# A change to a kernel

A Trainium2 kernel in raw Bass. Each change is traced through the code before it is run; then its result is given, and at the end why.

## The inputs

From the reference program:

~~~python
kernel_name = 'mk_conv_preact_d2_conv_nchw64_r2_781dd5'
~~~

The reference program's inputs, by name, type and shape:

~~~text
x: float32 [8, 32, 128, 128]
L0_conv_w_x_r: float32 [32, 32, 16]
L0_conv_w_x_i: float32 [32, 32, 16]
L0_conv_w_y_r: float32 [32, 32, 16]
L0_conv_w_y_i: float32 [32, 32, 16]
L0_conv_mix_w: float32 [32, 32]
L0_conv_mix_b: float32 [32]
L1_conv_w_om: float32 [27, 32, 3, 3]
L1_conv_b_om: float32 [27]
L1_conv_weight: float32 [32, 32, 3, 3]
L1_conv_bias: float32 [32]
~~~

## The kernel

This version passes the check below. Parts that the changes do not touch are left out, as marked.

~~~python
import itertools
import concourse.bass as bass
from concourse import mybir
from contextlib import ExitStack
fp32 = mybir.dt.float32
fp16 = mybir.dt.float16
i32 = mybir.dt.int32
u32 = mybir.dt.uint32
ALU = mybir.AluOpType
ACT = mybir.ActivationFunctionType
AX = mybir.AxisListType
C = 32
H = W = 128
IPG = 4
P = IPG * C
HW = H * W
MODES = 16
KS = 3
TAPS = KS * KS
REACH = 2
NSH = 2 * REACH + 1
TILE_R, TILE_C = 2, 4
WIN_R, WIN_C = TILE_R + 2 * REACH, TILE_C + KS - 1 + 2 * REACH
REG = WIN_R * WIN_C
HALF = P // 2
TOP, LEFT = 3, 4
PADR = TOP + H + TOP
PADC = LEFT + W + LEFT
NT = W // TILE_C
NTP = NT // 2
NPAIR = H // TILE_R
NSET = NPAIR + 1
PX = TILE_R * W
OMC = 3 * TAPS
OMG = IPG * C
SQ = NSH * NSH
BLK = 32
QUADS = P // BLK
ROWS = KS * TILE_R
PB = ROWS * IPG
ROUNDS = KS
RPX = PB * BLK
EPX = PB * NTP
SLOT = IPG * NTP
TAPC = KS * TILE_C * ROWS
VROW = NT * KS * TILE_C
PRE = ROWS // 2
HTP = NTP // 2
VGROUPS = [(0, 6), (6, 11), (11, 16)]
NG = len(VGROUPS)
PLACES = ((1, 0), (0, 0), (0, 1), (0, 2), (1, 2), (1, 1))
FILLS = ((0, 1, 4), (1, 4, 6), (1, 0, 1))
RING = 4
TCH = 4
TPC = NTP // TCH
BN_EPS = 1e-5
XCH = 512
NXC = HW // XCH
RPC = XCH // W
LOADS = 8
XHR = 8
def build(nc, g_count, x, wxr, wxi, wyr, wyi, mixt, mixb, womt, bom, wct, biasc,
          dft, inv, ident_d, perm, sel, cols, gtab, out):
    ctx = ExitStack()
    with ctx:
        def sb(name, shape, dt=fp32):
            return ctx.enter_context(nc.sbuf_tensor(name, shape, dt))
        def pb(name, shape, dt=fp32):
            return ctx.enter_context(nc.psum_tensor(name, shape, dt))
        def sem(name):
            return ctx.enter_context(nc.semaphore(name))
        x1_d = nc.dram_tensor("x1_scratch", (g_count * P, HW), fp32, kind="Internal").ap()
        xh_d = nc.dram_tensor("xh_scratch", (g_count * P, PADR * PADC), fp32, kind="Internal").ap()
        xt_d = nc.dram_tensor("xt_scratch", (g_count * IPG * HW, C), fp32, kind="Internal").ap()
        AW = SLOT * TAPC
        VW = ROWS * VROW
        UW = 2 * KS * PB * NSH
        OMW = IPG * TILE_R * PADC
# ... lines 79 to 81 left out
        X = [big[:, g * HW:(g + 1) * HW] for g in range(g_count)]
        A = areas[0].rearrange("p (n k) -> p n k", n=SLOT)
        VS = areas[1].rearrange("p (m k x) -> p m k x", m=ROWS, k=KS)
        XT = areas[2]
        PT = areas[3].rearrange("p (s n) -> p s n", s=KS)
        U = areas[4]
        HT = areas[5].rearrange("p (f s n) -> p f s n", f=2 * KS, s=RING)
# ... lines 89 to 128 left out
        def take(rows, n, dt=fp32):
            t = big[0:rows, at[0]:at[0] + n]
            at[0] += n
            return t if dt == fp32 else t.bitcast(dt)
        g_row = take(P, W)
        g_rowT = take(P, P)
# ... lines 135 to 157 left out
        g_out = take(C, W)
        pE = pb("pE", [P, QUADS * 512])
        pD = [pE[:, i * 512:(i + 1) * 512] for i in range(2)]
        pH = [pE[:, i * 512:(i + 1) * 512] for i in range(2, 4)]
        pVV = pb("pVV", [P, 2 * 512])
        pV = [pVV[:, i * 512:(i + 1) * 512] for i in range(2)]
        pO = pVV[:, :].rearrange("p (r n) -> p r n", r=2)
        pM = pb("pM", [P, 512])
        pR = pb("pR", [P, 512])
        ident_ld = sem("ident_ld")
        const_ld = sem("const_ld")
        zeroed = sem("zeroed")
        blocks_ld = sem("blocks_ld")
        x_ld = [[sem(f"x_ld{g}_{i}") for i in range(LOADS)] for g in range(g_count)]
        stats_done = sem("stats_done")
        colsum_done = sem("colsum_done")
        aggr = sem("aggr")
        sd_done = sem("sd_done")
        dve_own = sem("dve_own")
# ... lines 177 to 202 left out
        sub_done = sem("sub_done")
        reach_done = sem("reach_done")
        msk_done = sem("msk_done")
        abs_done = sem("abs_done")
        lin_done = sem("lin_done")
        hats_done = sem("hats_done")
        prod_done = sem("prod_done")
        pt_done = sem("pt_done")
        e_done = sem("e_done")
        e_act = sem("e_act")
        e_dve = sem("e_dve")
        strips_done = sem("strips_done")
        t_done = sem("t_done")
        xt_done = sem("xt_done")
        v_done = sem("v_done")
        v_act = sem("v_act")
        v_dve = sem("v_dve")
        conv_done = sem("conv_done")
        conv_read = sem("conv_read")
        out_ready = sem("out_ready")
        reach_col = sem("reach_col")
        reach_row = sem("reach_row")
        flag_set = sem("flag_set")
        g_const = sem("g_const")
        g_row_ld = sem("g_row_ld")
        g_row_T = sem("g_row_T")
# ... lines 229 to 235 left out
        OWN = 31
        NCONST = 9
        NBLOCK = 5 * IPG + KS
        N_XH = H // XHR
        SETS = g_count * NSET
        LOADROWS = H // LOADS
        LOADCH = NXC // LOADS
        def wait(eng, s, v):
            if not (isinstance(v, int) and v <= 0):
                eng.wait_ge(s, v)
        def of_parity(n, g, q, skipped):
            return (n - q) - 2 * sum(1 for k in range(2) if (k * NSET + skipped) % 2 == q and
                                     (k < g or (k == g and skipped == 0)))
        def steps(eng, step, unroll, apart=False):
            def peeled(first, end):
                for N in range(first, end):
                    step(N, N % RING, {k: 0 <= N + k < SETS for k in range(-1, 4)}, lambda n: divmod(n, NSET))
            def looped(first, end, g):
                loops = (end - first) // unroll
                with eng.Fori(0, loops) as j:
                    for u in range(unroll):
                        step(j * unroll + (first + u), (first + u) % RING, {k: True for k in range(-1, 4)},
                             lambda n, g=g: (g, n - g * NSET))
                return first + loops * unroll
            at = -3
            for g in range(g_count if apart else 1):
                peeled(at, g * NSET + (5 if apart else 2))
                at = looped(g * NSET + (5 if apart else 2), ((g + 1) * NSET if apart else SETS) - 3, g)
            peeled(at, SETS + 1)
        def evacuate(gi, h):
            t0, t1 = VGROUPS[gi]
            x0, x1 = (h * NTP + t0) * TILE_C, (h * NTP + t1) * TILE_C
            dst = VS.rearrange("p m k x -> p (m k) x")[:, :, x0:x1]
            return dst, pV[h][:, 0:(t1 - t0) * TAPC].rearrange("p (n x) -> p n x", n=ROWS * KS)
        def expanded(kx, h):
            src = pE[:, h * 1024:(h + 1) * 1024].rearrange("p (a n) -> p a n", a=2)[:, :, 0:EPX]
            dst = A.rearrange("p n (r a m) -> p r a n m", r=ROUNDS, a=QUADS)
            return dst[:, kx, 2 * h:2 * h + 2], src.rearrange("p a (m n) -> p a n m", n=SLOT)
        def tiles_of(q, h, half):
            x = LEFT - KS + (h * NTP + half * HTP) * TILE_C
            w = win[:, q, 0:WIN_R, x:x + WIN_C]
            return bass.AP(w.tensor, w.offset, [w.ap[0], [TILE_C, HTP], [PADC, WIN_R], [1, WIN_C]])
        block = ctx.enter_context(nc.Block())
        @block.sync
        def _(sp):
            def load_images(g):
                xg = x[g * IPG:(g + 1) * IPG].rearrange("b c h w -> (b c) (h w)")
                for i in range(LOADS):
                    lo, hi = i * LOADROWS * W, (i + 1) * LOADROWS * W
                    sp.dma_start(X[g][:, lo:hi], xg[:, lo:hi]).then_inc(x_ld[g][i], 16)
            sp.dma_start(ident[:, :], ident_d).then_inc(ident_ld, 16)
            load_images(0)
            for dst, src in ((dft_s[:, :], dft), (inv_s[:, :], inv),
                             (wsp[:, 0, :], wxr.rearrange("c o f -> c (o f)")),
                             (wsp[:, 1, :], wxi.rearrange("c o f -> c (o f)")),
# ... lines 291 to 293 left out
                             (perm_s[:, :], perm), (sel_s[:, :, :], sel)):
                sp.dma_start(dst, src).then_inc(const_ld, 16)
            for g in range(1, g_count):
                load_images(g)
# ... lines 298 to 328 left out
            def load_window(n, q, place):
                g, local = place(n)
                wait(sp, strips_done, (n - 1) * 2)
                sp.nop(nofuse=True)
                sp.dma_start(win[:, q, 0:WIN_R, :].rearrange("p a b -> p (a b)"),
                             xh_d[g * P:(g + 1) * P, bass.ds(local * (TILE_R * PADC), WIN_R * PADC)]) \
                    .then_inc(win_ld[q], 16)
            def load_rows(n, place):
                g, local = place(n)
                src = local * (TILE_R * PADC)
                wait(sp, om_done, n)
                sp.nop(nofuse=True)
                for ky in range(KS):
                    rows = xh_d[g * P:(g + 1) * P, bass.ds(src + (TOP - 1 + ky) * PADC, TILE_R * PADC)]
                    sp.dma_start(wino[ky * C:(ky + 1) * C, :, :, :].rearrange("c b r x -> c b (r x)"),
                                 rows.rearrange("(b c) n -> c b n", b=IPG)).then_inc(wino_ld, 16)
            def halves_of(t, g, pair, i):
                return t[g * P:(g + 1) * P, bass.ds(pair * PX + i * W, W)].rearrange("(r p) n -> p r n", r=2)
            def step(N, s, on, place):
                q = s % 2
                if on[3]:
                    load_rows(N + 3, place)
                if on[1]:
                    load_window(N + 1, 1 - q, place)
                g, local = place(N)
                if on[0] and not (isinstance(local, int) and local == NPAIR):
                    wait(sp, conv_read, N - 1)
                    sp.nop(nofuse=True)
                    for i in range(TILE_R):
                        sp.dma_start(x1r[i * HALF:(i + 1) * HALF, q, :, :], halves_of(x1_d, g, local, i)) \
                            .then_inc(x1_ld[q], 16)
                g, local = place(N - 1)
                if on[-1] and not (isinstance(local, int) and local == 0):
                    sp.wait_ge(out_ready, N - 1 - g)
                    sp.nop(nofuse=True)
                    for i in range(TILE_R):
                        sp.dma_start(halves_of(out, g, local - 1, i), outs[i * HALF:(i + 1) * HALF, 1 - q, :, :]) \
                            .then_inc(out_st[1 - q], 16)
# ... lines 367 to 402 left out
        def _(pool):
# ... lines 404 to 408 left out
            def product(n, slot, kx):
                if kx == 0:
                    pool.wait_ge(hats_done, n + 1)
                wait(pool, pt_done, (n - 1) * KS + (kx + 1))
                pool.nop(nofuse=True)
                end = slot * PB + PB // 2
                parts = [(end - PB, end, 0)] if slot else [(RING * PB - PB // 2, RING * PB, 0), (0, end, PB // 2)]
                for first, last, at in parts:
                    m = last - first
                    hy = ring[:, kx, first * NSH:last * NSH].rearrange("p (m s o) -> p m s o", s=NSH, o=1)
                    hx = ring[:, KS + kx, first * NSH:last * NSH].rearrange("p (m o s) -> p m o s", s=NSH, o=1)
                    shape = [P, m, NSH, NSH]
                    made = nc.gpsimd.tensor_tensor(
                        prod[:, kx, at:at + m, 0:SQ].rearrange("p m (a b) -> p m a b", a=NSH),
                        hy.to_broadcast(shape), hx.to_broadcast(shape), ALU.mult)
                made.then_inc(prod_done, 1)
            def cut_tiles(n, q, half):
                if half == 0:
                    pool.wait_ge(win_ld[q], (n - q) * 8 + 16)
                wait(pool, t_done, (n - 1) * TCH + 2 * half + 2)
                pool.nop(nofuse=True)
                for h in range(2):
                    last = nc.gpsimd.tensor_copy(
                        strips[:, half * HTP:(half + 1) * HTP, h, 0:REG].rearrange("p t (r x) -> p t r x", r=WIN_R),
                        tiles_of(q, h, half))
                last.then_inc(strips_done, 1)
# ... lines 435 to 438 left out
            def step(N, s, on, place):
                if on[1]:
                    cut_tiles(N + 1, 1 - s % 2, 0)
                    product(N + 1, (s + 1) % RING, 1)
                    product(N + 1, (s + 1) % RING, 2)
                if on[2]:
                    pool.wait_ge(lin_done, N + 3)
                    pool.wait_ge(msk_done, N + 3)
                    pool.nop(nofuse=True)
                    hy = HT[:, 0:KS, (s + 2) % RING, :].rearrange("p f (m k) -> p f m k", k=NSH)
                    m = msk[:, s % 2, :].rearrange("p (f m o) -> p f m o", f=KS, o=1)
                    nc.gpsimd.tensor_tensor(hy, hy, m.to_broadcast([P, KS, PB, NSH]),
                                            ALU.mult).then_inc(hats_done, 1)
                    product(N + 2, (s + 2) % RING, 0)
                if on[1]:
                    cut_tiles(N + 1, 1 - s % 2, 1)
# ... lines 455 to 457 left out
            with pool.If(far > 0):
                pool.wait_ge(g_ready, 1)
                for i in range(images):
                    m = g_sem[i // IPG]
                    at0 = (i % IPG) * H
                    with pool.Fori(0, H) as y:
                        pool.wait_ge(m["idx"], y + (at0 + 1))
                        pool.nop(nofuse=True)
                        for k in range(4 * TAPS):
                            nc.gpsimd.indirect_dma_start(
# ... lines 468 to 470 left out
                        pool.wait_ge(m["valT"], y + (at0 + 1))
                        pool.nop(nofuse=True)
        @block.scalar
        def _(act):
            act.wait_ge(const_ld, 16 * NCONST)
            def deviation(g, n):
                act.wait_ge(aggr, n * g_count + g + 1)
                nc.scalar.activation(col1[:, g, 5 * n:5 * n + 1], mv[:, g, 1:2], ACT.Sqrt,
                                     bias=cols_s[:, 3:4]).then_inc(sd_done, 1)
# ... lines 480 to 482 left out
            def normalize(g, j, q):
                nc.scalar.activation(
                    stg[:, q, :, LEFT:LEFT + W],
                    X[g][:, bass.ds(j * (2 * XHR * W) + q * XHR * W, XHR * W)]
                    .rearrange("p (a b) -> p a b", b=W),
                    ACT.Identity, bias=col1[:, g, 7:8], scale=col1[:, g, 6:7]).then_inc(xh_done, 1)
# ... lines 489 to 495 left out
                    first = 1
                with act.Fori(first, N_XH // 2) as j:
                    for q in range(2):
                        act.wait_ge(xh_st[q], (j + g * (N_XH // 2)) * 16)
                        normalize(g, j, q)
            act.wait_ge(x1_st, 16 * LOADS * g_count)
            act.wait_ge(blocks_ld, 16 * NBLOCK)
            def samples(n, gi):
                act.wait_ge(v_done, n * NG + (gi + 1))
                nc.scalar.activation(*evacuate(gi, 0), ACT.Copy).then_inc(v_act, 1)
            def table(n, kx):
                act.wait_ge(e_done, n * ROUNDS + (kx + 1))
                nc.scalar.activation(*expanded(kx, 0), ACT.Copy).then_inc(e_act, 1)
            def turned(n, k):
                act.wait_ge(t_done, n * TCH + (k + 1))
                nc.scalar.activation(XT[:, k * 512:(k + 1) * 512], pR[:, :], ACT.Copy).then_inc(xt_done, 1)
            def step(N, s, on, place):
                if on[0]:
                    table(N, 0)
                if on[2]:
                    act.wait_ge(sub_done, N + 3)
                    nc.scalar.activation(U, U, ACT.Abs).then_inc(abs_done, 1)
                    act.wait_ge(abs_done, N + 3)
                    wait(act, prod_done, N * KS)
                    nc.scalar.activation(HT[:, :, (s + 2) % RING, :],
                                         U.rearrange("p (f n) -> p f n", f=2 * KS), ACT.Relu,
                                         bias=cols_s[:, 1:2], scale=-1.0).then_inc(lin_done, 1)
                if on[0]:
                    table(N, 1)
                if on[3]:
                    act.wait_ge(om_done, N + 4)
                    nc.scalar.activation(
                        om_s[:, :].rearrange("p (i j t) -> p i j t", i=TILE_R, t=NT),
                        pM[:, 0:PX].rearrange("p (i t j) -> p i j t", i=TILE_R, t=NT),
                        ACT.Identity, bias=bom_s[:, 0:1]).then_inc(om_act, 1)
                if on[0]:
                    table(N, 2)
                    turned(N, 3)
                if on[3]:
                    act.wait_ge(omT_done, N + 4)
                    wait(act, hats_done, N + 2)
                    nc.scalar.activation(msk[:, 1 - s % 2, :], pM[:, 2 * KS * PB:3 * KS * PB],
                                         ACT.Sigmoid).then_inc(msk_done, 1)
                for k in range(TCH):
                    if on[0] and k < NG:
                        samples(N, k)
                    if on[1] and k < TCH - 1:
                        turned(N + 1, k)
            steps(act, step, RING)
            act.wait_ge(flag_set, 1)
            far = act.value_load(flag_i[0:1, 0:1], min_val=0, max_val=1)
            with act.If(far > 0):
                for i in range(images):
                    m = g_sem[i // IPG]
                    at0 = (i % IPG) * H
                    with act.Fori(0, H) as y:
                        act.wait_ge(m["own"], y * OWN + (at0 * OWN + 1))
                        nc.scalar.activation(g_mask, g_om[:, 2 * TAPS:OMC], ACT.Sigmoid).then_inc(m["act"], 1)
        @block.vector
        def _(dve):
            own = [0]
            def link(ins):
                own[0] += 1
                ins.then_inc(dve_own, 1)
                dve.wait_ge(dve_own, own[0])
# ... lines 561 to 589 left out
            for g in range(g_count):
                dve.wait_ge(hatT_done, g + 1)
                src = (pM, pR)[g]
                nc.vector.tensor_copy(rt[:, g, :, :].rearrange("p a b -> p (a b)"), src[:, 0:2 * P]) \
                    .then_inc(rt_done, 1)
# ... lines 595 to 603 left out
            for g in range(g_count):
                for d in range(2):
                    o = (g * 2 + d) * P
                    v = pV[0][0:C, o:o + P].rearrange("c (f r b) -> c b r f", f=MODES, r=2)
                    for b in range(IPG):
                        last = nc.vector.tensor_copy(bx[:, g, d, b, :].rearrange("c (r f) -> c r f", r=2),
# ... lines 610 to 612 left out
            nc.vector.tensor_copy(bt[:, 0:g_count, :, :].rearrange("p a b c -> p (a b c)"),
                                  pV[1][0:2 * MODES, 0:g_count * 2 * P]).then_inc(bt_done, 1)
            dve.wait_ge(inv_done, 1)
            for g in range(g_count):
                link(nc.vector.tensor_tensor(col1[:, g, 4:5], pR[:, g:g + 1], mixb_s[:, :], ALU.add))
                nc.vector.tensor_scalar(xx[:, g, 0, :], pM[:, g * 2 * H:g * 2 * H + H], col1[:, g, 4:5],
                                        None, ALU.add)
# ... lines 620 to 638 left out
                dve.wait_ge(aggr, g_count + g + 1)
                dve.wait_ge(sd_done, g_count + g + 1)
                link(nc.vector.reciprocal(col1[:, g, 6:7], col1[:, g, 5:6]))
                nc.vector.scalar_tensor_tensor(out=col1[:, g, 7:8], in0=mv[:, g, 0:1], scalar=-1.0,
                                               in1=col1[:, g, 6:7], op0=ALU.mult, op1=ALU.mult).then_inc(norm1, 1)
            dve.wait_ge(x1_st, 16 * LOADS * g_count)
            dve.wait_ge(xh_done, N_XH * g_count)
            def samples(n, gi):
                dve.wait_ge(v_done, n * NG + (gi + 1))
                nc.vector.tensor_copy(*evacuate(gi, 1)).then_inc(v_dve, 1)
            def table(n, kx):
                dve.wait_ge(e_done, n * ROUNDS + (kx + 1))
                nc.vector.tensor_copy(*expanded(kx, 1)).then_inc(e_dve, 1)
            def turn(n, kx):
                dve.wait_ge(prod_done, n * KS + (kx + 1))
                wait(dve, e_done, (n - 1) * ROUNDS + (kx + 1))
                nc.vector.transpose(PT[:, kx, :], prod[:, kx, :, :].rearrange("p m k -> p (m k)")) \
                    .then_inc(pt_done, 1)
            def output(n, q, place):
                g, local = place(n)
                first = isinstance(local, int) and local == 0
                last = isinstance(local, int) and local == NPAIR
                dve.wait_ge(conv_done, n + 1)
                if not first:
                    wait(dve, out_st[q], of_parity(n, g, q, 0) * 16)
                    nc.vector.scalar_tensor_tensor(out=outs[:, q, :, :], in0=pO[:, :, W:2 * W],
                                                   scalar=bias_s[:, 0:1], in1=begun[:, 1 - q, :, :],
                                                   op0=ALU.add, op1=ALU.add).then_inc(out_ready, 1)
                if not last:
                    dve.wait_ge(x1_ld[q], of_parity(n, g, q, NPAIR) * 16 + 32)
                    nc.vector.tensor_tensor(begun[:, q, :, :], pO[:, :, 0:W], x1r[:, q, :, :], ALU.add) \
                        .then_inc(conv_read, 1)
                else:
                    dve.wait_ge(out_ready, n - g)
                    dve.sem_inc(conv_read, 1)
            def step(N, s, on, place):
                if on[0]:
                    table(N, 0)
                if on[1]:
                    turn(N + 1, 0)
                if on[-1]:
                    output(N - 1, 1 - s % 2, place)
                if on[0]:
                    table(N, 1)
                if on[1]:
                    turn(N + 1, 1)
                if on[2]:
                    dve.wait_ge(abs_done, N + 3)
                    nc.vector.tensor_tensor(reach[:, :], U.rearrange("p (m k) -> p m k", k=NSH)[:, :, REACH],
                                            reach[:, :], ALU.max).then_inc(reach_done, 1)
                if on[0]:
                    table(N, 2)
                if on[1]:
                    turn(N + 1, 2)
                if on[0]:
                    samples(N, 0)
                if on[3]:
                    dve.wait_ge(msk_done, N + 4)
                    wait(dve, lin_done, N + 3)
                    wait(dve, reach_done, N + 3)
                    off = pM[:, 0:2 * KS * PB].rearrange("p (m o) -> p m o", o=1)
                    shape = [P, 2 * KS * PB, NSH]
                    grid = cols_s[:, 4:4 + NSH].rearrange("p (a k) -> p a k", a=1)
                    nc.vector.tensor_tensor(U.rearrange("p (m k) -> p m k", k=NSH), off.to_broadcast(shape),
                                            grid.to_broadcast(shape), ALU.subtract).then_inc(sub_done, 1)
                if on[0]:
                    for gi in range(1, NG):
                        samples(N, gi)
            steps(dve, step, 2, True)
            dve.wait_ge(reach_done, SETS)
            link(nc.vector.tensor_reduce(rmax[:, :], reach[:, :], AX.X, ALU.max))
            nc.vector.tensor_tensor(rmax[:, :], rmax[:, :], cols_s[:, 2:3], ALU.min).then_inc(reach_col, 1)
            dve.wait_ge(reach_row, 1)
            link(nc.vector.tensor_reduce(flag[:, 0:1], pM[0:1, 0:P], AX.X, ALU.max))
            link(nc.vector.tensor_scalar(flag[:, 1:2], flag[:, 0:1], float(REACH), None, ALU.is_gt))
            nc.vector.tensor_copy(flag_i[:, :], flag[:, 1:2]).then_inc(flag_set, 1)
            dve.wait_ge(flag_set, 1)
            far = dve.value_load(flag_i[0:1, 0:1], min_val=0, max_val=1)
            with dve.If(far > 0):
# ... lines 718 to 722 left out
                def v4(t):
                    return t.rearrange("p (a d k) -> p a d k", a=2, d=2)
                for i in range(images):
                    m = g_sem[i // IPG]
                    at0 = (i % IPG) * H
                    with dve.Fori(0, H) as y:
                        done = [0]
                        def chain(ins):
                            done[0] += 1
                            ins.then_inc(m["own"], 1)
                            dve.wait_ge(m["own"], y * OWN + (at0 * OWN + done[0]))
                        v = nc.vector
                        dve.wait_ge(m["om"], y + (at0 + 1))
                        chain(v.tensor_tensor(g_om, pR[:, 0:OMC], g_bom, ALU.add))
                        chain(v.tensor_tensor(g_pos, g_om[:, 0:2 * TAPS], g_tab[:, 0:2 * TAPS], ALU.add))
                        chain(v.tensor_scalar(g_pos[:, 0:TAPS], g_pos[:, 0:TAPS],
                                              g_tab[:, bass.ds(y + 2 * TAPS, 1)], None, ALU.add))
                        chain(v.tensor_scalar(g_pos, g_pos, -2.0, float(H + 1), ALU.max, ALU.min))
                        chain(v.tensor_copy(g_int, g_pos))
                        chain(v.tensor_copy(g_flo, g_int))
# ... lines 743 to 751 left out
                        chain(v.tensor_tensor(g_cw, g_cw, g_in, ALU.mult))
                        chain(v.tensor_scalar(g_cor, g_cor, 0.0, float(H - 1), ALU.max, ALU.min))
                        dve.wait_ge(m["act"], y + (at0 + 1))
                        for a in range(2):
# ... lines 756 to 766 left out
                        for n in range(4):
                            dve.wait_ge(g_gather[i][n], (y + 1) * (16 * TAPS))
                            val = g_val[:, n * TAPS * C:(n + 1) * TAPS * C].rearrange("p (k c) -> p k c", c=C)
                            coef = g_coef[:, n * TAPS:(n + 1) * TAPS].rearrange("p (k o) -> p k o", o=1) \
                                .to_broadcast([P, TAPS, C])
                            dst = g_acc if n == 0 else g_tmp
                            chain(v.tensor_tensor(dst.rearrange("p (k c) -> p k c", c=C), val, coef, ALU.mult))
                            if n:
                                chain(v.tensor_tensor(g_acc, g_acc, g_tmp, ALU.add))
# ... lines 776 to 781 left out
                        dve.wait_ge(m["conv"], y + (at0 + 1))
                        v.scalar_tensor_tensor(out=g_out, in0=pV[0][0:C, 0:W], scalar=bias_s[0:C, 0:1], in1=g_x1,
                                               op0=ALU.add, op1=ALU.add).then_inc(m["out"], 1)
        @block.tensor
        def _(pe):
            mm = nc.tensor.matmul
            pe.wait_ge(ident_ld, 16)
            for g in range(g_count):
                def add_rows(k, start, stop):
                    return mm(pD[g][:, :], ident[:, :], X[g][:, bass.ds(k * XCH, XCH)], start=start, stop=stop)
                for i in range(LOADS):
                    pe.wait_ge(x_ld[g][i], 16)
                    lo, hi = i * LOADCH, (i + 1) * LOADCH
                    if i == 0:
                        add_rows(0, True, False)
                        lo += 1
                    if i == LOADS - 1:
                        hi -= 1
                    with pe.Fori(lo, hi) as k:
                        add_rows(k, False, False)
                add_rows(NXC - 1, False, True).then_inc(colsum_done, 1)
            pe.wait_ge(const_ld, 16 * NCONST)
            for g in range(g_count):
                pe.wait_ge(hat_done, 2 * g + 2)
                for d in range(2):
                    last = nc.tensor.transpose((pM, pR)[g][:, d * P:(d + 1) * P], hats[:, g, d, :], ident[:, :])
                last.then_inc(hatT_done, 1)
            for g in range(g_count):
                pe.wait_ge(rt_done, g + 1)
                for d in range(2):
                    for b in range(IPG):
                        o = d * P + b * 2 * MODES
                        last = mm(pH[g][0:C, o:o + 2 * MODES], rt[:, g, d, b * C:(b + 1) * C], dft_s[:, :],
                                  start=True, stop=True)
                last.then_inc(dft_done, 1)
            for g in range(g_count):
                pe.wait_ge(fs_done, g + 1)
                for d in range(2):
                    for f in range(MODES):
                        o = ((g * 2 + d) * MODES + f) * 2 * IPG
                        dst = pV[0][0:C, o:o + 2 * IPG]
                        for part in range(2):
                            w = wsp[:, 2 * d + part, :].rearrange("c (o f) -> c o f", f=MODES)[:, :, f]
                            src = fs[:, g, d, f, 1 - part:3 - part, :].rearrange("c a b -> c (a b)")
                            last = mm(dst, w, src, start=(part == 0), stop=(part == 1))
            last.then_inc(box_done, 1)
            pe.wait_ge(bx_done, 1)
            for g in range(g_count):
                for d in range(2):
                    for b in range(IPG):
                        o = (g * 2 + d) * P + b * C
                        last = nc.tensor.transpose(pV[1][0:2 * MODES, o:o + C], bx[:, g, d, b, :],
                                                   ident[0:C, 0:C])
            last.then_inc(boxT_done, 1)
            pe.wait_ge(bt_done, 1)
            for g in range(g_count):
                for d in range(2):
                    o = (g * 2 + d) * H
                    mm(pM[:, o:o + H], bt[:, g, d, :], inv_s[:, :], start=True, stop=True)
                last = mm(pR[:, g:g + 1], mwb[:, :], col1[:, g, 2:3], start=True, stop=True)
            last.then_inc(inv_done, 1)
            def mix(g, j, q):
                mm(pD[q][:, :], wm[:, g, :], X[g][:, bass.ds(j * (2 * XCH) + q * XCH, XCH)],
                   start=True, stop=True).then_inc(mix_done, 1)
            for g in range(g_count):
                first = 0
                if g == 0:
                    for q in range(2):
                        mix(g, 0, q)
                    first = 1
                with pe.Fori(first, NXC // 2) as j:
                    for q in range(2):
                        pe.wait_ge(x1_rows, j * 2 + (g * NXC + q - 1))
                        mix(g, j, q)
            pe.wait_ge(blocks_ld, 16 * NBLOCK)
            def spread(n, kx):
                pe.wait_ge(pt_done, n * KS + (kx + 1))
                wait(pe, e_act, n * ROUNDS + kx)
                wait(pe, e_dve, n * ROUNDS + kx)
                for i2 in range(TILE_R):
                    for h, u in itertools.product(range(2), range(QUADS)):
                        part = slice(u * BLK, (u + 1) * BLK)
                        src = PT[part, kx, :].rearrange("p (m b t) -> p m b t", m=ROWS, b=IPG)
                        o = pE[h * HALF:(h + 1) * HALF, u * 512:u * 512 + EPX] \
                            .rearrange("p (m b t) -> p m b t", m=ROWS, b=IPG)
                        last = mm(o[:, i2::TILE_R], sel_s[part, i2 * KS + kx, :],
                                  src[:, i2::TILE_R, :, h * NTP:(h + 1) * NTP], start=True, stop=True)
                last.then_inc(e_done, 1)
            def gather(n, gi):
                t0, t1 = VGROUPS[gi]
                if gi == 0:
                    pe.wait_ge(e_act, n * ROUNDS + ROUNDS)
                    pe.wait_ge(e_dve, n * ROUNDS + ROUNDS)
                    wait(pe, conv_read, n)
                pe.wait_ge(xt_done, n * TCH + (t1 + TPC - 1) // TPC)
                wait(pe, v_act, n * NG + gi)
                wait(pe, v_dve, n * NG + gi)
                pe.nop(nofuse=True)
                for t in range(t0, t1):
                    for b, h in itertools.product(range(IPG), range(2)):
                        part = slice(h * HALF, h * HALF + REG)
                        o = pV[h][b * C:(b + 1) * C, 0:(t1 - t0) * TAPC] \
                            .rearrange("p (m k x) -> p k x m", m=ROWS, k=KS)
                        x = (t - t0) * TILE_C
                        last = mm(o[:, :, x:x + TILE_C, :], XT[part, t * P + b * C:t * P + (b + 1) * C],
                                  A[part, b * NTP + t, :], start=True, stop=True)
                last.then_inc(v_done, 1)
            def turn_rows(n, k):
                wait(pe, xt_done, n * TCH + k)
                pe.wait_ge(strips_done, n * 2 + (k // 2 + 1))
                for u in range(TPC):
                    last = nc.tensor.transpose(pR[:, u * P:(u + 1) * P],
                                               strips[:, k * TPC + u, :, :].rearrange("p h x -> p (h x)"),
                                               ident[:, :])
                last.then_inc(t_done, 1)
            def offsets(n):
                wait(pe, sub_done, n)
                pe.wait_ge(wino_ld, n * (16 * KS) + 16 * KS)
                for kx in range(KS):
                    x0 = LEFT - 1 + kx
                    for b in range(IPG):
                        last = mm(pM[b * C:(b + 1) * C, 0:PX], wom[:, kx, :], wino[0:KS * C, b, :, x0:x0 + W],
                                  start=(kx == 0), stop=(kx == KS - 1))
                last.then_inc(om_done, 1)
            def turn_offsets(n):
                pe.wait_ge(om_act, n + 1)
                o = pM[:, 0:3 * KS * PB].rearrange("p (f m b) -> p f m b", f=3 * KS, m=ROWS)
                place_of = perm_s[:, :].rearrange("p (f m b) -> p f m b", f=3 * KS, m=ROWS)
                for i, m0, m1 in FILLS:
                    last = mm(o[:, :, m0:m1], om_s[:, i * W:(i + 1) * W], place_of[:, :, m0:m1],
                              start=True, stop=True)
                last.then_inc(omT_done, 1)
            def convolve(n):
                pe.wait_ge(v_act, n * NG + NG)
                pe.wait_ge(v_dve, n * NG + NG)
                pe.nop(nofuse=True)
                rows = [[m for m in PLACES[:PRE] + PLACES[PRE:] if m[0] == i] for i in range(TILE_R)]
                for turn in range(KS):
                    for kx in range(KS):
                        for i, r, o in itertools.product(range(TILE_R), range(2), range(2)):
                            mine = [PLACES.index(p) for p in rows[i]]
                            ahead = [p for p in mine if p < PRE]
                            behind = [p for p in mine if p >= PRE]
                            order = ahead + behind if i == 0 else behind + ahead
                            at = order[turn]
                            same = ahead if at < PRE else behind
                            m = at + PRE if at < PRE else at - PRE
                            part = slice(r * HALF, (r + 1) * HALF)
                            c = 0 if at < PRE else W
                            to = (i * 2 + o) * C
                            last = mm(pV[r][to:to + C, c:c + W],
                                      wc[part, PLACES[at][1] * KS + kx, o * C:(o + 1) * C], VS[part, m, kx, :],
                                      start=(at == same[0] and kx == 0), stop=(at == same[-1] and kx == KS - 1))
                last.then_inc(conv_done, 1)
            def step(N, s, on, place):
                if on[0]:
                    spread(N, 0)
                if on[-1]:
                    convolve(N - 1)
                if on[0]:
                    spread(N, 1)
                if on[3]:
                    offsets(N + 3)
                if on[0]:
                    spread(N, 2)
                    turn_rows(N, 3)
                if on[3]:
                    turn_offsets(N + 3)
                for k in range(TCH):
                    if on[0] and k < NG:
                        gather(N, k)
                    if on[1] and k < TCH - 1:
                        turn_rows(N + 1, k)
            steps(pe, step, 1)
            pe.wait_ge(reach_col, 1)
            pe.wait_ge(out_ready, NPAIR * g_count)
            nc.tensor.transpose(pM[0:1, 0:P], rmax[:, :], ident[:, :]).then_inc(reach_row, 1)
            pe.wait_ge(flag_set, 1)
            far = pe.value_load(flag_i[0:1, 0:1], min_val=0, max_val=1)
            with pe.If(far > 0):
                pe.wait_ge(g_const, 64)
                for g in range(g_count):
                    with pe.Fori(0, H) as r:
                        pe.wait_ge(g_row_ld, (r + (g * H + 1)) * 16)
                        nc.tensor.transpose(pM[:, 0:P], g_row, ident[:, :]).then_inc(g_row_T, 1)
                for i in range(images):
                    m = g_sem[i // IPG]
                    at0 = (i % IPG) * H
                    with pe.Fori(0, H) as y:
                        pe.wait_ge(m["load"], (y + (at0 + 1)) * 32)
                        for t in range(TAPS):
                            ky, kx = divmod(t, KS)
                            x0 = LEFT - 1 + kx
                            last = mm(pR[:, 0:OMC], g_win[:, ky, x0:x0 + W], g_wom[:, t, :],
                                      start=(t == 0), stop=(t == TAPS - 1))
                        last.then_inc(m["om"], 1)
                        pe.wait_ge(m["own"], (y + (at0 + 1)) * OWN)
                        for j in range(KS):
                            last = nc.tensor.transpose(pM[0:KS * C, j * W:(j + 1) * W],
                                                       g_acc[:, j * KS * C:(j + 1) * KS * C], ident[:, :])
                        last.then_inc(m["valT"], 1)
                        pe.wait_ge(m["copy"], y + (at0 + 1))
                        for j in range(KS):
                            last = mm(pV[0][0:C, 0:W], g_wc[:, j, :], g_vT[:, j * W:(j + 1) * W],
                                      start=(j == 0), stop=(j == KS - 1))
                        last.then_inc(m["conv"], 1)
def constants():
# ... lines 989 to 1003 left out
    a["cols"] = cols
    perm = np.zeros((IPG, BLK, 3, KS, ROWS, IPG), np.float32)
    for f, kx, m, b in itertools.product(range(3), range(KS), range(ROWS), range(IPG)):
        perm[b, f * TAPS + PLACES[m][1] * KS + kx, f, kx, m, b] = 1
    a["perm"] = perm.reshape(P, 3 * KS * PB)
    sel = np.zeros((QUADS, BLK, TILE_R, KS, HALF), np.float32)
    for u, sy, sx, i, kx in itertools.product(range(QUADS), range(NSH), range(NSH), range(TILE_R), range(KS)):
# ... lines 1011 to 1013 left out
    a["gtab"] = np.concatenate([np.broadcast_to(k // KS - 1.0, (P, TAPS)),
                                (k % KS - 1.0)[None, :] + np.arange(W)[:, None],
                                np.broadcast_to(np.arange(H) * 1.0, (P, H))], 1).astype(np.float32)
    return a
def kernel(x, L0_conv_w_x_r, L0_conv_w_x_i, L0_conv_w_y_r, L0_conv_w_y_i, L0_conv_mix_w, L0_conv_mix_b,
           L1_conv_w_om, L1_conv_b_om, L1_conv_weight, L1_conv_bias):
# ... lines 1020 to 1037 left out
    args = [nc.dram_tensor("in_" + k, arrays[k].shape, mybir.dt.from_np(arrays[k].dtype),
                           kind="ExternalInput").ap() for k in names]
    out = nc.dram_tensor("out", (n * C, HW), fp32, kind="ExternalOutput").ap()
# ... lines 1041 to 1044 left out
~~~

## The check

Each version is built for the chip and then run in the instruction-level simulator with its race detector on. The run must end, and the outputs must be finite and agree with the reference within bounds. A version can fail by a data race, a semaphore race, a deadlock, NaN or inf, wrong values, a read of memory that it has not written, or a refusal by the build. The simulator fills memory that was never written with NaN and refuses most reads of bytes that still belong to an earlier tile.

## Change 1, to the kernel above

~~~diff
--- before.py
+++ after.py
@@ -164,6 +164,8 @@
         pO = pVV[:, :].rearrange("p (r n) -> p r n", r=2)
         pM = pb("pM", [P, 512])
         pR = pb("pR", [P, 512])
+        pG = [pV, [pE[:, 0:512], pE[:, 512:1024]], [pE[:, 1024:1536], pE[:, 1536:2048]]]
+        pT = [pR, pV[0], pV[0], pR]
         ident_ld = sem("ident_ld")
         const_ld = sem("const_ld")
         zeroed = sem("zeroed")
@@ -209,8 +211,7 @@
         prod_done = sem("prod_done")
         pt_done = sem("pt_done")
         e_done = sem("e_done")
-        e_act = sem("e_act")
-        e_dve = sem("e_dve")
+        e_read = sem("e_read")
         strips_done = sem("strips_done")
         t_done = sem("t_done")
         xt_done = sem("xt_done")
@@ -266,7 +267,7 @@
             t0, t1 = VGROUPS[gi]
             x0, x1 = (h * NTP + t0) * TILE_C, (h * NTP + t1) * TILE_C
             dst = VS.rearrange("p m k x -> p (m k) x")[:, :, x0:x1]
-            return dst, pV[h][:, 0:(t1 - t0) * TAPC].rearrange("p (n x) -> p n x", n=ROWS * KS)
+            return dst, pG[gi][h][:, 0:(t1 - t0) * TAPC].rearrange("p (n x) -> p n x", n=ROWS * KS)
         def expanded(kx, h):
             src = pE[:, h * 1024:(h + 1) * 1024].rearrange("p (a n) -> p a n", a=2)[:, :, 0:EPX]
             dst = A.rearrange("p n (r a m) -> p r a n m", r=ROUNDS, a=QUADS)
@@ -505,10 +506,10 @@
                 nc.scalar.activation(*evacuate(gi, 0), ACT.Copy).then_inc(v_act, 1)
             def table(n, kx):
                 act.wait_ge(e_done, n * ROUNDS + (kx + 1))
-                nc.scalar.activation(*expanded(kx, 0), ACT.Copy).then_inc(e_act, 1)
+                nc.scalar.activation(*expanded(kx, 0), ACT.Copy).then_inc(e_read, 1)
             def turned(n, k):
                 act.wait_ge(t_done, n * TCH + (k + 1))
-                nc.scalar.activation(XT[:, k * 512:(k + 1) * 512], pR[:, :], ACT.Copy).then_inc(xt_done, 1)
+                nc.scalar.activation(XT[:, k * 512:(k + 1) * 512], pT[k][:, 0:512], ACT.Copy).then_inc(xt_done, 1)
             def step(N, s, on, place):
                 if on[0]:
                     table(N, 0)
@@ -530,17 +531,19 @@
                         ACT.Identity, bias=bom_s[:, 0:1]).then_inc(om_act, 1)
                 if on[0]:
                     table(N, 2)
+                    turned(N, 2)
                     turned(N, 3)
                 if on[3]:
                     act.wait_ge(omT_done, N + 4)
                     wait(act, hats_done, N + 2)
                     nc.scalar.activation(msk[:, 1 - s % 2, :], pM[:, 2 * KS * PB:3 * KS * PB],
                                          ACT.Sigmoid).then_inc(msk_done, 1)
-                for k in range(TCH):
-                    if on[0] and k < NG:
-                        samples(N, k)
-                    if on[1] and k < TCH - 1:
-                        turned(N + 1, k)
+                if on[0]:
+                    for gi in range(NG):
+                        samples(N, gi)
+                if on[1]:
+                    turned(N + 1, 0)
+                    turned(N + 1, 1)
             steps(act, step, RING)
             act.wait_ge(flag_set, 1)
             far = act.value_load(flag_i[0:1, 0:1], min_val=0, max_val=1)
@@ -648,7 +651,7 @@
                 nc.vector.tensor_copy(*evacuate(gi, 1)).then_inc(v_dve, 1)
             def table(n, kx):
                 dve.wait_ge(e_done, n * ROUNDS + (kx + 1))
-                nc.vector.tensor_copy(*expanded(kx, 1)).then_inc(e_dve, 1)
+                nc.vector.tensor_copy(*expanded(kx, 1)).then_inc(e_read, 1)
             def turn(n, kx):
                 dve.wait_ge(prod_done, n * KS + (kx + 1))
                 wait(dve, e_done, (n - 1) * ROUNDS + (kx + 1))
@@ -691,7 +694,8 @@
                 if on[1]:
                     turn(N + 1, 2)
                 if on[0]:
-                    samples(N, 0)
+                    for gi in range(NG):
+                        samples(N, gi)
                 if on[3]:
                     dve.wait_ge(msk_done, N + 4)
                     wait(dve, lin_done, N + 3)
@@ -701,9 +705,6 @@
                     grid = cols_s[:, 4:4 + NSH].rearrange("p (a k) -> p a k", a=1)
                     nc.vector.tensor_tensor(U.rearrange("p (m k) -> p m k", k=NSH), off.to_broadcast(shape),
                                             grid.to_broadcast(shape), ALU.subtract).then_inc(sub_done, 1)
-                if on[0]:
-                    for gi in range(1, NG):
-                        samples(N, gi)
             steps(dve, step, 2, True)
             dve.wait_ge(reach_done, SETS)
             link(nc.vector.tensor_reduce(rmax[:, :], reach[:, :], AX.X, ALU.max))
@@ -856,8 +857,11 @@
             pe.wait_ge(blocks_ld, 16 * NBLOCK)
             def spread(n, kx):
                 pe.wait_ge(pt_done, n * KS + (kx + 1))
-                wait(pe, e_act, n * ROUNDS + kx)
-                wait(pe, e_dve, n * ROUNDS + kx)
+                if kx == 0:
+                    wait(pe, v_act, n * NG)
+                    wait(pe, v_dve, n * NG)
+                else:
+                    pe.wait_ge(e_read, (n * ROUNDS + kx) * 2)
                 for i2 in range(TILE_R):
                     for h, u in itertools.product(range(2), range(QUADS)):
                         part = slice(u * BLK, (u + 1) * BLK)
@@ -870,27 +874,31 @@
             def gather(n, gi):
                 t0, t1 = VGROUPS[gi]
                 if gi == 0:
-                    pe.wait_ge(e_act, n * ROUNDS + ROUNDS)
-                    pe.wait_ge(e_dve, n * ROUNDS + ROUNDS)
                     wait(pe, conv_read, n)
-                pe.wait_ge(xt_done, n * TCH + (t1 + TPC - 1) // TPC)
-                wait(pe, v_act, n * NG + gi)
-                wait(pe, v_dve, n * NG + gi)
-                pe.nop(nofuse=True)
+                    pe.wait_ge(e_read, (n * ROUNDS + ROUNDS) * 2)
+                    pe.wait_ge(xt_done, n * TCH + 3)
+                    pe.nop(nofuse=True)
+                if gi == 1:
+                    pe.wait_ge(xt_done, n * TCH + TCH)
+                    pe.nop(nofuse=True)
                 for t in range(t0, t1):
                     for b, h in itertools.product(range(IPG), range(2)):
                         part = slice(h * HALF, h * HALF + REG)
-                        o = pV[h][b * C:(b + 1) * C, 0:(t1 - t0) * TAPC] \
+                        o = pG[gi][h][b * C:(b + 1) * C, 0:(t1 - t0) * TAPC] \
                             .rearrange("p (m k x) -> p k x m", m=ROWS, k=KS)
                         x = (t - t0) * TILE_C
                         last = mm(o[:, :, x:x + TILE_C, :], XT[part, t * P + b * C:t * P + (b + 1) * C],
                                   A[part, b * NTP + t, :], start=True, stop=True)
                 last.then_inc(v_done, 1)
             def turn_rows(n, k):
-                wait(pe, xt_done, n * TCH + k)
+                wait(pe, xt_done, n * TCH + k - k % 2)
                 pe.wait_ge(strips_done, n * 2 + (k // 2 + 1))
+                if k == 1:
+                    wait(pe, v_act, (n - 1) * NG + 1)
+                if k == 2:
+                    wait(pe, conv_read, n)
                 for u in range(TPC):
-                    last = nc.tensor.transpose(pR[:, u * P:(u + 1) * P],
+                    last = nc.tensor.transpose(pT[k][:, u * P:(u + 1) * P],
                                                strips[:, k * TPC + u, :, :].rearrange("p h x -> p (h x)"),
                                                ident[:, :])
                 last.then_inc(t_done, 1)
@@ -914,6 +922,7 @@
             def convolve(n):
                 pe.wait_ge(v_act, n * NG + NG)
                 pe.wait_ge(v_dve, n * NG + NG)
+                wait(pe, xt_done, min((n + 1) * TCH + 2, SETS * TCH) if isinstance(n, int) else n * TCH + (TCH + 2))
                 pe.nop(nofuse=True)
                 rows = [[m for m in PLACES[:PRE] + PLACES[PRE:] if m[0] == i] for i in range(TILE_R)]
                 for turn in range(KS):
@@ -944,14 +953,16 @@
                     offsets(N + 3)
                 if on[0]:
                     spread(N, 2)
+                    turn_rows(N, 2)
                     turn_rows(N, 3)
                 if on[3]:
                     turn_offsets(N + 3)
-                for k in range(TCH):
-                    if on[0] and k < NG:
-                        gather(N, k)
-                    if on[1] and k < TCH - 1:
-                        turn_rows(N + 1, k)
+                if on[0]:
+                    for gi in range(NG):
+                        gather(N, gi)
+                if on[1]:
+                    turn_rows(N + 1, 0)
+                    turn_rows(N + 1, 1)
             steps(pe, step, 1)
             pe.wait_ge(reach_col, 1)
             pe.wait_ge(out_ready, NPAIR * g_count)
~~~

### Trace

1. The hunks in order.
   - New views: `pG[0]` = the two pV banks, `pG[1]` = pE banks 0 and 1, `pG[2]` = pE banks 2 and 3; `pT = [pR, pV[0], pV[0], pR]`.
   - `e_act` and `e_dve` become one semaphore, `e_read`.
   - `evacuate` reads `pG[gi][h]`.
   - Scalar: `table` increments `e_read`; `turned` reads `pT[k]`; `turned(N, 2)` moves beside `turned(N, 3)`; samples and turns no longer alternate.
   - Vector: `table` increments `e_read`; all three `samples` move ahead of the subtraction.
   - Tensor: `spread`, `gather`, `turn_rows` and `convolve` get other waits; `turn_rows(N, 2)` moves into step N.

2. Sizes. TAPC = 3·4·6 = 72, so groups of 6, 5 and 5 tiles take 432, 360 and 360 fp32 columns, each inside a 512-column bank. EPX = 24·16 = 384. Nothing new is allocated; `pT[k][:, 0:512]` is one whole bank, legal for ScalarE to read and TensorE to write.

3. Can `e_read`, raised by two engines, be met by a wrong mix? `spread(n, 1)` waits for `(3n+1)*2`. For n=0 that is 2. ScalarE's `table(0, 1)` needs `e_done` ≥ 2, which `spread(0, 1)` itself raises, so before this wait each engine can have added at most one. Value 2 means one from each. At n=10, kx=2, the wait is 64, the greatest sum then possible, 32 from each. `gather(n, 0)` waits for `(3n+3)*2`; for n=0, 6, three from each, and the next table needs `spread(n+1, 0)`, later on the same queue. Every wait takes all increments that can exist.

4. `spread(n, 0)` no longer waits on the tables. It waits `v_act` and `v_dve` ≥ 3n. For n=1 that is 3 and 3, so all groups of set 0 have left pE. The table reads of set 0 were covered when `gather(0, 0)` waited `e_read` ≥ 6 on this queue. For n=0 both waits are skipped, as the old values 0 also were, so the mixing banks keep the ordering they had. Table A is safe too: `table(n, 0)` follows `e_done` of `spread(n, 0)`, which follows the earlier gathers.

5. Do gathers 1 and 2 collide with readers of pE? Both follow the `e_read` wait in gather 0. ScalarE then reads banks 0 and 2, VectorE 1 and 3, each after its `v_done`. While gather 2 writes banks 2 and 3, readers are on pV or banks 0 and 1. The Trainium skill's PSUM page makes any two engines in one bank and quadrant an error; here they are in different banks or behind semaphores.

6. pV[0] has five uses per set; follow set n.
   - `turn_rows(n, 1)`, at the end of step n-1, waits `v_act ≥ 3(n-1)+1`. ScalarE alone evacuates pV[0], so group 0 of set n-1 is out. For n=0 the wait is skipped; earlier use was the box results, and TensorE passed `bx_done` before it.
   - `convolve(n-1)` in step n waits `xt_done ≥ 4n+2`: `turned(n, 1)` has read the bank. It also has all v counts of n-1.
   - `turn_rows(n, 2)` waits `conv_read ≥ n`: `output(n-1)` has read pO. Its other pO read precedes the incrementing one in VectorE's FIFO, and the set-end case waits `out_ready` before `sem_inc`.
   - `turned(n, 2)` reads; `gather(n, 0)` waits `xt_done ≥ 4n+3` before writing.
   Each link has a wait.

7. pR: `turn_rows(n, 0)` waits `xt_done ≥ 4n`, past `turned(n-1, 3)`; k=3 waits 4n+2, past `turned(n, 0)`. For k=1 the value is 4n, for k=2 it is 4n+2, past `turned(n, 1)`.

8. XT: gather 0 reads tiles 0 to 5, columns below 768, turns 0 and 1; it waits for three. Gathers 1 and 2 run to column 2048 and wait for all four. Overwrites by `turned(n+1, 0)` need `t_done` 4(n+1)+1, whose transpose follows gather(n) on TensorE, which the skill's tensor page says completes MATMULs in program order.

9. Does the last `convolve` hang? With n = SETS-1 the value is min(4·SETS+2, 4·SETS) = 4·SETS, and exactly 4·SETS turns exist. The loop ends before SETS-3, so its unclamped value 4n+6 is reachable. The first call, n=0, waits 6: `turned(1, 0)` and `turned(1, 1)`, issued at the end of ScalarE step 0.

10. Is there a cycle in a middle step N? TensorE: `spread(N, 0)` needs VectorE samples of N-1; `convolve(N-1)` needs ScalarE turns from step N-1; `spread(N, 1)` needs both `table(N, 0)`. `turn_rows(N, 2)` needs `conv_read` N: VectorE reaches `output(N-1)` after `turn(N+1, 0)`, which needs `product(N+1, 0)` from pool step N-1. It also needs `strips_done ≥ 2N+2`, from pool step N-1, whose `cut_tiles(N, ·, 1)` needs `t_done ≥ 4N`, TensorE step N-1. None reaches forward.

11. VectorE now puts samples before the subtraction. Samples need gather(N), which needs `turned(N, 3)`, ahead of the mask on ScalarE, and `turn_offsets(N+3)`, which needs `om_act`, earlier still. `offsets(N+3)` in step N needs `sub_done ≥ N+3`, made in VectorE step N-1 after samples of N-1, whose gathers are TensorE step N-1. ScalarE's Abs in step N needs the same count. `msk_done ≥ N+4` comes before ScalarE's samples(N) and needs only `hats_done ≥ N+2`, pool step N-1. The order closes.

12. First and last trips. At N=-1, `turn_rows(0, 0)` and `(0, 1)` run with skipped waits except `strips_done ≥ 1`, from pool's step -1. At step 0, `turn_rows(0, 2)` waits `xt_done ≥ 2`. At N=SETS-1 `on[1]` is false and only samples remain.

13. VS: group writes of set n follow `v_done` of gather(n), which on TensorE follows `convolve(n-1)`, the old reader. `convolve(n)` waits all three counts from both engines. The strips buffer keeps its `t_done` guards: half 0 waits for turns 0 and 1, half 1 for all four.

14. No failure is found. The riskiest access is the transposes of chunks 1 and 2 into pV[0], shared with group 0 and the convolution; `wait(pe, v_act, (n - 1) * NG + 1)`, the `xt_done` wait in `convolve`, `wait(pe, conv_read, n)` and `n * TCH + 3` in `gather` close it. The remaining doubt is how the race detector regards the shared `e_read`, though each wait demands the full sum. The forecast is a pass.

Verdict before the run: it passes the check (chance of passing: 85 in 100).

### Result

The version passed the check. It also gave the right result on a Trainium2 chip.

## Why change 1 passed

A near version failed with a semaphore race:

~~~text
SemaphoreRace: PE (I-6616) waits for semaphore $169 v_read >= 2, which can be met by DVE (I-3858) (incremented it to 1), Activation (I-2495) (incremented it to 2) and also by Activation (I-2495) (incremented it to 2), Activation (I-2497) (incremented it to 4): on hardware the wait may pass after either.
~~~

From that version to this one:

~~~diff
--- before.py
+++ after.py
@@ -217,5 +217,6 @@
         xt_done = sem("xt_done")
         v_done = sem("v_done")
-        v_read = sem("v_read")
+        v_act = sem("v_act")
+        v_dve = sem("v_dve")
         conv_done = sem("conv_done")
         conv_read = sem("conv_read")
@@ -503,5 +504,5 @@
             def samples(n, gi):
                 act.wait_ge(v_done, n * NG + (gi + 1))
-                nc.scalar.activation(*evacuate(gi, 0), ACT.Copy).then_inc(v_read, 1)
+                nc.scalar.activation(*evacuate(gi, 0), ACT.Copy).then_inc(v_act, 1)
             def table(n, kx):
                 act.wait_ge(e_done, n * ROUNDS + (kx + 1))
@@ -648,5 +649,5 @@
             def samples(n, gi):
                 dve.wait_ge(v_done, n * NG + (gi + 1))
-                nc.vector.tensor_copy(*evacuate(gi, 1)).then_inc(v_read, 1)
+                nc.vector.tensor_copy(*evacuate(gi, 1)).then_inc(v_dve, 1)
             def table(n, kx):
                 dve.wait_ge(e_done, n * ROUNDS + (kx + 1))
@@ -858,5 +859,6 @@
                 pe.wait_ge(pt_done, n * KS + (kx + 1))
                 if kx == 0:
-                    wait(pe, v_read, n * (2 * NG))
+                    wait(pe, v_act, n * NG)
+                    wait(pe, v_dve, n * NG)
                 else:
                     pe.wait_ge(e_read, (n * ROUNDS + kx) * 2)
@@ -893,5 +895,5 @@
                 pe.wait_ge(strips_done, n * 2 + (k // 2 + 1))
                 if k == 1:
-                    wait(pe, v_read, (n - 1) * (2 * NG) + 2)
+                    wait(pe, v_act, (n - 1) * NG + 1)
                 if k == 2:
                     wait(pe, conv_read, n)
@@ -919,5 +921,6 @@
                 last.then_inc(omT_done, 1)
             def convolve(n):
-                pe.wait_ge(v_read, (n * NG + NG) * 2)
+                pe.wait_ge(v_act, n * NG + NG)
+                pe.wait_ge(v_dve, n * NG + NG)
                 wait(pe, xt_done, min((n + 1) * TCH + 2, SETS * TCH) if isinstance(n, int) else n * TCH + (TCH + 2))
                 pe.nop(nofuse=True)
~~~

The easiest place to break is `turn_rows(n, 1)`, which now transposes into `pV[0]`, the bank that `gather(n-1, 0)` filled and only ScalarE evacuates. The line that keeps it right is `wait(pe, v_act, (n - 1) * NG + 1)`: `v_act` is raised by ScalarE alone, in group order, so the count names group 0.

The near version waited there for `(n - 1) * (2 * NG) + 2` on a shared `v_read`; for n=1 that is 2, the value in the message. In this change gathers 1 and 2 wait for no evacuation, because each group has its own banks. ScalarE and VectorE can then run ahead of each other over three groups. Two can be one increment from each, or two from one engine. The message gives two sets of increments that meet the wait: one from DVE and one from Activation, or two from Activation. Its rule: "on hardware the wait may pass after either". By the code, two VectorE samples would meet it with group 0 still unread by ScalarE (that interleaving was not run).

The shared `e_read` passes since each wait takes the whole sum that can then exist: `spread(0, 1)` waits for 2, and no second table can start before it. The `v_read` waits in `spread` and `convolve` also took full sums.

The trace in hindsight. Step 6 decided it: "ScalarE alone evacuates pV[0]", with `v_act` counting that engine only. Step 3 decided `e_read`, and the pass settles the doubt left in step 14 for the simulator's detector; the chip run gave the right result.

False words:
- Step 1, "all three `samples` move ahead of the subtraction": `samples(N, 0)` stood ahead of it already; only groups 1 and 2 move.
- Step 5, "readers are on pV or banks 0 and 1": ScalarE may also still read the mask from `pM`, another bank.
- Step 6, "five uses per set": four write-and-read rounds: turn 1, convolve, turn 2, gather 0.
- Step 11, "needs only `hats_done ≥ N+2`": the mask also waits `omT_done` ≥ N+4, raised by `turn_offsets(N+3)`, ahead of gather(N) on TensorE.
- Step 12, "only samples remain": the tables, `turned(N, 2)` and `turned(N, 3)` also run at SETS-1.

Step 6's `bx_done` remark for n=0 rests partly on left-out lines.

To carry over. When a change lets two engines run several groups ahead and merges their counters, check that every increment a wait does not count is ordered after the wait or after the increments that it counts, as when the wait takes the full sum that can exist at that point; where neither holds, as here, a wait on the counter of the one engine that reads the bank is one cure.
